# A change to a kernel

A Trainium2 kernel in raw Bass for eight cores. Each change is traced through the code before it is run; then its result is given, and at the end why.

## The inputs

The reference program's inputs, by name, type and shape, before any split over the cores:

~~~text
x: float32 [32, 64, 128]
ctx_1024: float32 [32, 1601, 128]
L0_xattn_Wq: float32 [128, 128]
L0_xattn_bq: float32 [128]
L0_xattn_Wk: float32 [128, 128]
L0_xattn_bk: float32 [128]
L0_xattn_Wv: float32 [128, 128]
L0_xattn_bv: float32 [128]
L0_xattn_Wo: float32 [128, 128]
L0_attn_w_qkv: float32 [128, 384]
L0_attn_b_qkv: float32 [384]
L0_attn_a_q: float32 [8, 16]
L0_attn_b_q: float32 [16, 8]
L0_attn_a_v: float32 [8, 16]
L0_attn_b_v: float32 [16, 8]
L0_attn_w_proj: float32 [128, 128]
L0_attn_b_proj: float32 [128]
L0_ffn_gate_w: float32 [8, 128]
L0_ffn_w1: float32 [8, 512, 128]
L0_ffn_w2: float32 [8, 128, 512]
L0_ffn_w3: float32 [8, 512, 128]
~~~

## The kernel

This version passes the check below. Parts that the changes do not touch are left out, as marked.

~~~python
from contextlib import ExitStack
import concourse.bass as bass
from concourse import mybir
import numpy as np
F32 = mybir.dt.float32
BF16 = mybir.dt.bfloat16
U32 = mybir.dt.uint32
I32 = mybir.dt.int32
ALU = mybir.AluOpType
ACT = mybir.ActivationFunctionType
AX = mybir.AxisListType
CORES = 8
B_ALL, N, C = 32, 64, 128
B = B_ALL // CORES
M = 1601
H, D = 16, 8
T = B * N
TILES = T // 128
PAIRS = H // 2
GROUPS = 2
GP = PAIRS // GROUPS
MT = -(-M // 128)
MPAD = MT * 128
LAST_ROWS = M - 128 * (MT - 1)
K_PART = [0, 1, 2, 0, 1, 0]
Q_PART = [0, 0, 0, 1, 1, 2]
SLOTS = len(K_PART)
ROWS = SLOTS * 2 * D
CUTS = [(0, 402), (402, 400), (802, 400), (1202, 399)]
NCUT = len(CUTS)
UC = GP * NCUT
# ... lines 32 to 42 stand in the diff
KMID_AT_FIRST = {(0, 8): 0, (0, 11): 1, (1, 1): 2, (1, 4): 3}
K1_MID_AT = {2: 0, 3: 1, 4: 2, 5: 3}
V_AT = {2: 0, 4: 1, 6: 2, 8: 3}
L_AT = {(0, 1, 10): 0, (1, 1, 10): 1, (1, 1, 12): 2, (2, 0, 2): 3}
SUMS_AT = {6: 0, 8: 1}
S2_BANKS = 3
QST_AT = 3
# ... lines 50 to 57 stand in the diff
EXPERTS, HID = 8, 512
HT = HID // 128
EPS = 1e-5
ROOT_BITS = float(0x5f3759df)
ROOT_STEPS = 3
ROOT_OPS = 2 + 3 * ROOT_STEPS - 1
SCALE = float(D) ** -0.5
LORA = 2.0
R = 16
BLOCKS = 4
N_FILLS = 6
WARM = 40
ONES_TWICE = 1.0019378662109375
HG = H // BLOCKS
SUM_ROWS = [16 + n % 16 for n in range(32)]
STAGES = ["turn", "q", "k", "v", "s0", "s1", "w0", "w1", "values", "project", "turn again", "gate"]
STAGE = {name: n for n, name in enumerate(STAGES)}
A_FROM = GROUPS * (B // TILES) + 1
STAGE_AT = {"turn": 10, "q": 12, "k": 13, "v": 16, "s0": 18, "s1": 20, "w0": 24, "w1": 25, "values": 27, "project": 29}
READ_LAG = 1
SHARED = STAGES[:5]
OWN_BANK = {"s1": 2, "w0": 0, "w1": 1, "values": 2, "project": 0, "turn again": 1, "gate": 0}
NORM_AT = {1: (0, 4), 2: (31, 32)}
EXP_AT = {"s0": 20, "s1": 22}
SUM_AT = {"s0": 21, "s1": 23}
EARLY_EXPERTS = 8
JOBS = [(e, (0,)) for e in range(EARLY_EXPERTS)] + [(e, (0, 1)) for e in range(EARLY_EXPERTS, EXPERTS)]
JOBS += [(e, (1,)) for e in range(EARLY_EXPERTS)]
UNITS = [(j, at) for j, (e, tiles) in enumerate(JOBS) for at in range(0, HT, HT // len(tiles))]
LAST_UNIT = [max(n for n, (jj, _) in enumerate(UNITS) if jj == j) for j in range(len(JOBS))]
FIRST = [("ident", 128), ("WqT0", 128), ("WkT0", 128), ("bq0", 1), ("bk0", 1), ("block_heads", 2 * GROUPS)]
BASE = [("WqT", C), ("WkT", C), ("bq", 1), ("bk", 1), ("head_rows", 2)]
CROSS = [("WvT", C), ("WoT", C), ("bv", 128), ("WoP", GROUPS * 2 * C)]
SELF = [("wqT", C), ("wvT", C), ("head_block", 128), ("Wp", C), ("WpP", GROUPS * C), ("sbv", 128),
        ("wk", HG * 128), ("sbk", HG), ("sbq", 2), ("gateT", EXPERTS), ("iota", EXPERTS), ("bp", C)]
LORAS = [("aqT", C), ("bbq", C), ("avT", C), ("bbv", C)]
def width(pack):
    return sum(w for _, w in pack)
def column(pack, name):
    at = 0
    for n, w in pack:
        if n == name:
            return slice(at, at + w)
        at += w
INS = {
    "x": (T, C), "ctxT": (B, C, M), "first": (128, width(FIRST)), "base": (128, width(BASE)),
    "cross": (128, width(CROSS)),
    "self": (128, width(SELF)), "lora": (R, width(LORAS)),
    "W1T": (C, EXPERTS, HID), "W3T": (C, EXPERTS, HID), "W2T": (128, EXPERTS, HT, C),
}
def neighbour(b, g, k):
    return divmod(GROUPS * b + g + k, GROUPS)
def k_at(b, g, m):
    return (K_AT if b else K_AT_FIRST).get((g, m)) if b + 2 < B else None
# ... lines 112 to 131 stand in the diff
    return max((i + 1 for i in range(n) if s1_bank(i) == bank), default=0)
def uses():
    out = [("m", 0, 0)]
    for b in range(B):
        for g in range(GROUPS):
            for s in range(MT):
                if (c := k_at(b, g, s)) is not None:
# ... lines 139 to 145 stand in the diff
                if (b, g, s) in L_AT:
                    out.append(("l", 0, L_AT[b, g, s]))
                out += [("a", 0, STAGE[n]) for n in SHARED if STAGE_AT[n] == MT * (GROUPS * b + g - A_FROM) + s]
    out.append(("y", B - 1, 0))
    return out
ORDER = uses()
IN_FRONT = [("k0", 0, 0), ("k0", 0, 1), ("k", 0, 0), ("k", 0, 1), ("k0", 0, 2), ("k", 0, 2), ("k0", 0, 3), ("k", 0, 3)]
IN_FRONT += [("k", 1, c) for c in range(NCUT)] + [("v", 0, 0), ("m", 0, 0)] + [("v", 0, c) for c in range(1, NV)]
IN_RING = [u for u in IN_FRONT if u[0] != "m"]
USE = {u: n for n, u in enumerate(IN_FRONT + [u for u in ORDER if u[0] != "a" and u not in IN_FRONT])}
def front_bank(kind, b, c):
    return 3 + IN_RING.index((kind, b, c)) % 3
def perceiver(nc, t, out):
    ctx = ExitStack()
    def sb(name, shape, dt=F32, where=ctx):
        return where.enter_context(nc.sbuf_tensor(name, shape, dt))
    def sem(name):
        return ctx.enter_context(nc.semaphore(name))
    def wait(eng, s, v):
        if v > 0:
            eng.wait_ge(s, v)
    def unit(b, g):
        return GROUPS * b + g
    def there(b, g=0):
        return 0 <= b < B
    def late(b, g, m):
        return MT * (unit(b, g) - A_FROM) + m
    def stage_at(tile, lag=0):
        for name, at in STAGE_AT.items():
            if at + lag == tile:
                return name
    def norm_tiles(n):
        return range(TILES) if n == 0 else [(n - 1) // 2]
    def norm_columns(n):
        tiles = norm_tiles(n)
# ... lines 181 to 183 left out
    with ctx:
# ... lines 185 to 232 left out
        V2 = sb("V2", [128, B, PAIRS, 32])
# ... lines 234 to 250 left out
        Qst = sb("Qst", [128, B, GROUPS, GP, 128], BF16, where=early)
        Kst = sb("Kst", [128, 2, PAIRS, MPAD], BF16, where=early)
        V = sb("V", [128, 2, MT, PAIRS, 32], where=early)
        P = sb("P", [128, P_SLOTS, 512], where=early)
# ... lines 255 to 289 left out
        ctx_in = [sem(f"ctx_in{n}") for n in range(B)]
# ... lines 291 to 365 left out
        def a_read(k, name):
            return {
                "turn": (ln_ev, 2 * k + 2), "q": (q2_done, k + 1), "k": (k2_done, 2 * k + 2), "v": (v2_done, 2 * k + 2),
                "s0": (c_sub, 2 * k + 1), "s1": (c_sub, 2 * k + 2), "w0": (c_trv, 2 * k + 1), "w1": (c_trv, 2 * k + 2),
                "values": (c_o, k + 1), "project": (x2_done, k + 1), "turn again": (ln_ev, 2 * k + 3),
# ... lines 371 to 381 left out
                eng.wait_ge(root, done + 3 * step + 4)
                eng.tensor_tensor(y, y, t, ALU.mult).then_inc(root if step < ROOT_STEPS - 1 else ln_stat, 1)
            eng.wait_ge(ln_stat, 4 * n + 3)
        block = ctx.enter_context(nc.Block())
        @block.sync
        def _(sp):
            sp.dma_start(x_all[:], t["x"].rearrange("(n p) c -> p n c", p=128)).then_inc(x_in, 16)
            for h, (at, w) in enumerate(HALF):
                sp.dma_start(ctx_of[0][:, at:at + w], t["ctxT"][0, :, at:at + w]).then_inc(ctx0_in[h], 16)
                if h == 0:
                    sp.dma_start(base[:], t["base"]).then_inc(base_in, 16)
            sp.dma_start(ctx_of[1], t["ctxT"][1]).then_inc(ctx_in[1], 16)
            sp.dma_start(cross[:], t["cross"]).then_inc(cross_in, 16)
            def group_rows(g):
                return slice(C // GROUPS * g, C // GROUPS * (g + 1))
            def q_slots():
                for s in range(SLOTS):
                    sp.dma_start(Qall[s:ROWS:SLOTS, :, :], qparts[:, Q_PART[s], :]).then_inc(qall_in, 16)
            def k_slots(b, g, parts=(0, 1, 2)):
                for s in range(SLOTS):
                    if K_PART[s] in parts:
                        sp.dma_start(Kst[s:ROWS:SLOTS, b % 2, GP * g:GP * g + GP, 0:M],
                                     Kpart[group_rows(g), b % 2, K_PART[s], :]).then_inc(kst_in[b % 2][g], 16)
            def k_stack(b):
                sp.wait_ge(klo_done, NCUT * (b + 1))
                for g in range(GROUPS):
                    sp.wait_ge(s2_done, MT * (unit(b - 2, g) + 1))
                    k_slots(b, g)
            sp.wait_ge(split, 4)
            q_slots()
            sp.wait_ge(khi1_done, NCUT)
            k_slots(0, 0, (0,))
            sp.wait_ge(kmid_done, NCUT)
            k_slots(0, 0, (1,))
# ... lines 416 to 424 stand in the diff
            k_slots(1, 0, (2,))
            k_slots(1, 1)
            for done in ones_made:
                sp.wait_ge(done, 1)
            sp.dma_start(Kst[96:99, 1, :, :], Kst[96:99, 0, :, :]).then_inc(ones_in, 16)
            sp.dma_start(selfw[:], t["self"]).then_inc(self_in, 16)
            sp.dma_start(lora[:], t["lora"]).then_inc(self_in, 16)
            sp.wait_ge(bank_full, 1 + USE["v", 0, NV - 1])
            sp.dma_start(ctx_of[3], t["ctxT"][3]).then_inc(ctx_in[3], 16)
            k_stack(2)
            sp.wait_ge(s2_done, MT + 1)
            sp.dma_start(W3T[:], t["W3T"]).then_inc(ffn_in, 16)
            k_stack(3)
            sp.wait_ge(bank_full, 1 + USE["v", 2, NV - 1])
            sp.dma_start(W1T[:], t["W1T"]).then_inc(ffn_in, 16)
            sp.wait_ge(bank_full, 1 + USE["v", B - 1, NV - 1])
            sp.wait_ge(qst_done, GROUPS * B)
            sp.dma_start(W2T[:], t["W2T"]).then_inc(ffn_in, 16)
            for k in range(TILES):
                sp.wait_ge(y_done, 1 + max(j for j, (e, tiles) in enumerate(JOBS) if k in tiles))
                sp.dma_start(out[128 * k:128 * k + 128], x_all[:, k, :]).then_inc(o_out, 16)
            sp.wait_ge(o_out, 16 * TILES)
        @block.gpsimd
        def _(pool):
            fills = [(Kst[0:96, n, :, M:MPAD], 0.0) for n in range(2)]
            fills += [(V[:, n, :, :, 16:32], 1.0) for n in range(2)]
            fills += [(lwq[:].rearrange("p a b c -> p (a b c)"), 0.0), (V2[:].rearrange("p a b c -> p (a b c)"), 0.0)]
            for n, (rows, value) in enumerate(fills):
                nc.gpsimd.memset(rows, value).then_inc(pads, 1)
                pool.wait_ge(pads, n + 1)
            nc.gpsimd.memset(ones_rows(0, 1), ONES_TWICE).then_inc(ones_made[1], 1)
            pool.wait_ge(ones_made[1], 1)
            def k_low(b, c):
                at, w = CUTS[c]
# ... lines 459 to 475 left out
            def divide(b, g):
                u = unit(b, g)
# ... lines 478 to 511 left out
            for b in range(B):
                for c in range(NCUT):
                    if b + 2 < B:
# ... lines 515 to 517 left out
                    if b + 2 < B:
                        k_low(b + 2, c)
                if b == B // TILES:
                    inverse_deviations(pool, 1)
                if b == B - 1:
# ... lines 523 to 525 left out
            divide(B - 1, 1)
# ... lines 527 to 531 left out
        def _(pe):
# ... lines 533 to 539 left out
            def bank(kind, b, c):
# ... lines 541 to 543 left out
                last, bb, cc = ORDER[before]
                if last == "a":
                    pe.wait_ge(*a_read(bb, STAGES[cc]))
# ... lines 547 to 553 left out
                pe.wait_ge(read, of_batch * bb + cc + 1)
            def bank_in_front(kind, b, c):
                before = IN_RING.index((kind, b, c)) - 3
                if before >= 0:
                    last, bb, cc = IN_RING[before]
                    pe.wait_ge({"k0": k0_done, "k": kf_done, "v": v_done}[last], NCUT * bb + cc + 1)
# ... lines 560 to 576 left out
            def v_chunk(b, c):
# ... lines 578 to 584 left out
                for m in range(VT * c, min(VT * c + VT, MT)):
                    w = 128 if m < MT - 1 else LAST_ROWS
# ... lines 587 to 589 left out
            def s1(b, g, n):
                u = unit(b, g)
                j, c = chunk_of(n)
                at, w = CUTS[c]
                number = S1_NUMBER[b, g, n]
                to = ps[:, s1_bank(number), 0:w]
                if b == 0:
                    if n == 0:
                        pe.wait_ge(q0_done, 1)
                    if j == 0:
                        pe.wait_ge(k0_done, c + 1)
                    if number == FIRST_BANKS.index(7):
                        pe.wait_ge(proj_ev, 1)
                    wait(pe, max_done, s1_before(number))
                    block = slice(32 * j, 32 * j + 32)
                    mm(to, Q0[block, g, :], K0[block, at:at + w], start=True, stop=True).then_inc(s1_done, 1)
                    return
                if n == 0:
                    pe.wait_ge(qst_done, u + 1)
                    pe.wait_ge(kst_in[b % 2][g], 16 * SLOTS * (b // 2 + 1))
                wait(pe, max_done, s1_before(number))
                mm(to, Qst[0:ROWS, b, g, j, :], Kst[0:ROWS, b % 2, GP * g + j, at:at + w],
                   start=True, stop=True).then_inc(s1_done, 1)
            def max_to_rows(b, g):
                if b or g:
                    bank("m", b, g)
                pe.wait_ge(nm_chain, 5 * unit(b, g) + 5)
# ... lines 617 to 619 left out
            def s2(b, g, m):
                u = unit(b, g)
# ... lines 622 to 630 left out
                n = MT * u + m
# ... lines 632 to 637 left out
            def av(b, g, m):
                u = unit(b, g)
                if m == 0:
                    pe.wait_ge(v_done, NV * (b + 1))
                    wait(pe, o_read, u)
                    if u == 0:
                        pe.wait_ge(max_done, s1_before(len(S1_NUMBER), 6))
                n = MT * u + m
                pe.wait_ge(exp_done, n + 1)
                w = 128 if m < MT - 1 else LAST_ROWS
                for j in range(GP):
                    last = mm(psO[32 * j:32 * j + 32, 0:128], V[0:w, b % 2, m, GP * g + j, :],
                              P[0:w, n % P_SLOTS, 128 * j:128 * j + 128], start=(m == 0), stop=(m == MT - 1))
                last.then_inc(av_done, 1)
            def project_out(b):
                bank("y", b, 0)
                pe.wait_ge(norm_done, unit(b, 1) + 1)
# ... lines 655 to 665 left out
            def first_s1(g, c):
                for n in range(GP * c, GP * c + GP):
                    s1(0, g, n)
# ... lines 669 to 678 left out
            first_k_chunk(2)
            k_chunk(0, 2)
            first_s1(0, 2)
            first_k_chunk(3)
            k_chunk(0, 3)
            first_s1(0, 3)
            for c in range(NCUT):
                k_chunk(1, c)
            v_chunk(0, 0)
            pe.wait_ge(made, 2)
            max_to_rows(0, 0)
            first_s1(1, 0)
            v_chunk(0, 1)
            v_chunk(0, 2)
            first_s1(1, 1)
            v_chunk(0, 3)
            pe.wait_ge(pads, N_FILLS)
            def into_projections(part):
                bank("l", 0, part)
                if part == 0:
                    mm(psM[:, 0:128], of_cross("bv"), of_cross("WoT"), start=True, stop=True)
                    pe.wait_ge(self_in, 16 * 2)
                    mm(psM[:, 128:256], of_lora("aqT"), of_lora("bbq"), start=True, stop=True)
                    last = mm(psM[:, 256:384], of_lora("avT"), of_lora("bbv"), start=True, stop=True)
                if part == 1:
                    pe.wait_ge(lora_ev, 4)
                    last = mm(psM, of_self("wqT"), lwq[:].rearrange("p a b c -> p (a b c)"), start=True, stop=True)
                if part == 2:
                    mm(psM[:, 0:128], of_self("wvT"), lwv[:], start=True, stop=True)
                    mm(psM[:, 128:256], lwv[:], of_self("sbv"), start=True, stop=True)
                    for a in range(HG):
                        last = mm(psM[:, 256 + 2 * a:258 + 2 * a], lwq[:, a].rearrange("p b c -> p (b c)"),
                                  of_self("sbq"), start=True, stop=True)
                if part == 3:
# ... lines 713 to 739 stand in the diff
                    if (b, g, m) in L_AT:
                        into_projections(L_AT[b, g, m])
                    if name := stage_at(late(b, g, m)):
                        stage(0, name)
            def stage(k, name):
                if k == 0 and name in SHARED:
                    bank("a", 0, STAGE[name])
                elif k == 0:
                    before = [n for n in STAGES[:STAGE[name]] if OWN_BANK.get(n) == OWN_BANK[name]]
                    pe.wait_ge(*(a_read(0, before[-1]) if before else (max_done, len(S1_NUMBER))))
                elif STAGE[name] < 2:
                    pe.wait_ge(max_done, len(S1_NUMBER))
                    pe.wait_ge(x1_done, B)
                else:
                    pe.wait_ge(*a_read(k, STAGES[STAGE[name] - 2]))
                to = a_bank(k, name)
                tokens = slice(128 * k, 128 * k + 128)
                if name == "turn":
                    turn_tiles(2 * k + 1, to)
                elif name in ("q", "k"):
                    pe.wait_ge(ln_ev, 2 * k + 2)
                    w, done = (Wq2[:], q2_pe) if name == "q" else (of_self("wk"), k2_pe)
                    for a in range(HG):
                        last = mm(to[:, 128 * a:128 * a + 128], w[:, 128 * a:128 * a + 128], xnT[:, tokens],
                                  start=True, stop=True)
                    last.then_inc(done, 1)
                elif name == "v":
                    pe.wait_ge(ln_ev, 2 * k + 2)
                    for e in range(2):
                        at = 128 * k + N * e
                        for h in range(2):
                            last = mm(to[N * h:N * h + N, 64 * e:64 * e + 64], xnT[:, at:at + N], Wv2[:, h, :],
                                      start=True, stop=True)
                    last.then_inc(v2_pe, 1)
                elif name in ("s0", "s1"):
                    pe.wait_ge(q2_done, k + 1)
                    pe.wait_ge(k2_done, 2 * k + 2)
                    for i in range(2):
                        r = 32 * (2 * (name == "s1") + i)
# ... lines 779 to 783 left out
                        if i == 0:
                            last.then_inc(c_half, 1)
                            pe.wait_ge(c_half, 2 * k + (name == "s1") + 1)
# ... lines 787 to 793 left out
                elif name == "values":
# ... lines 795 to 804 left out
                    pe.wait_ge(c_o, k + 1)
                    for g in range(GROUPS):
                        last = mm(to[:, 0:128], O2[:, g, :], WpP[:, g, :], start=(g == 0), stop=(g == GROUPS - 1))
                    last.then_inc(c_y, 1)
                elif name == "turn again":
                    turn_tiles(2 * k + 2, to)
                elif name == "gate":
                    pe.wait_ge(ln_ev, 2 * k + 3)
                    mm(to[:, 0:EXPERTS], xnT[:, tokens], of_self("gateT"), start=True, stop=True).then_inc(g_pe, 1)
            def hidden(n, parts=(0, 1)):
                j, at = UNITS[n]
                e, tiles = JOBS[j]
                pe.wait_ge(ln_ev, 2 * tiles[-1] + 3)
                tokens = slice(128 * tiles[0], 128 * tiles[-1] + 128)
                wait(pe, h_done, n - 1)
                w = 128 * len(tiles)
                for which in parts:
                    W = (W1T, W3T)[which]
                    for i in range(512 // w):
                        m = at + i
                        last = mm(ps[:, 1 + 2 * which + n % 2, w * i:w * i + w], W[:, e, 128 * m:128 * m + 128],
                                  xnT[:, tokens], start=True, stop=True)
                    last.then_inc(h_pe, 1)
            def expert_out(j):
                e, tiles = JOBS[j]
                pe.wait_ge(h_done, LAST_UNIT[j] + 1)
                wait(pe, y_done, j - 1)
                w = 128 * len(tiles)
                for k in range(len(tiles)):
                    for m in range(HT):
                        at = w * m + 128 * k
                        last = mm(ps[:, 5 + j % 2, 128 * k:128 * k + 128], hT[:, j % 2, at:at + 128], W2T[:, e, m, :],
                                  start=(m == 0), stop=(m == HT - 1))
                last.then_inc(y_pe, 1)
            for b in range(B):
# ... lines 840 to 847 stand in the diff
            pe.wait_ge(exp_done, MT * GROUPS * B)
            hidden(0)
            hidden(1, (0,))
            project_out(B - 1)
            hidden(1, (1,))
            pe.wait_ge(o_read, GROUPS * B)
            expert_out(0)
            hidden(2)
            expert_out(1)
            hidden(3, (0,))
            stage(1, "turn")
            for name in ("q", "k", "v"):
                stage(1, name)
            hidden(3, (1,))
            stage(1, "s0")
            expert_out(2)
            stage(1, "s1")
            hidden(4)
            expert_out(3)
            hidden(5, (0,))
            stage(1, "w0")
            stage(1, "w1")
            hidden(5, (1,))
            stage(1, "values")
            expert_out(4)
            stage(1, "project")
            hidden(6)
            expert_out(5)
            hidden(7)
            stage(1, "turn again")
            expert_out(6)
            stage(1, "gate")
            expert_out(7)
            for n in range(EARLY_EXPERTS, len(UNITS)):
                hidden(n)
# ... lines 883 to 887 left out
        def _(act):
# ... lines 889 to 918 left out
            def v_in(b, c):
                n = min(VT, MT - VT * c)
                w = 128 if c < NV - 1 else LAST_ROWS
                act.wait_ge(bank_full, USE["v", b, c] + 1)
                if b >= 2 and c == 0:
                    act.wait_ge(av_done, MT * unit(b - 1, 0))
# ... lines 925 to 927 left out
            def exp(b, g, m):
                u = unit(b, g)
                act.wait_ge(s2_done, MT * u + m + 1)
                n = MT * u + m
                wait(act, av_done, n + 1 - P_SLOTS)
                nc.scalar.activation(P[:, n % P_SLOTS, :], psS2[:, n % S2_BANKS, :], ACT.Exp).then_inc(exp_done, 1)
            def rows(b, g):
                act.wait_ge(bank_full, USE["m", b, g] + 1)
                act.wait_ge(qst_done, unit(b, g) + 1)
                nc.scalar.activation(Qst[96:99, b, g, :, :], psM[96:99, :].rearrange("p (j q) -> p j q", j=GP),
                                     ACT.Copy).then_inc(max_rows, 1)
            def read_out(b, g):
                u = unit(b, g)
                act.wait_ge(av_done, MT * u + MT)
# ... lines 942 to 970 left out
            for c in range(NCUT):
                k_high(1, c)
            def keys(k, tiles):
                act.wait_ge(k2_pe, k + 1)
                for a in tiles:
                    last = nc.scalar.activation(K2[:, a, :], a_bank(k, "k")[:, 128 * a:128 * a + 128], ACT.Identity,
                                                bias=of_self("sbk")[:, a:a + 1])
                last.then_inc(k2_done, 1)
            def read(k, name):
                bank = a_bank(k, name)
                if name == "turn":
                    evacuate(2 * k + 1, bank)
                elif name == "k":
                    keys(k, range(HG // 2))
                elif name == "v":
                    act.wait_ge(v2_pe, k + 1)
                    for h in range(2):
                        nc.scalar.activation(V2[N * h:N * h + N, 2 * k:2 * k + 2, :, D * h:D * h + D],
                                             bank[N * h:N * h + N, 0:128].rearrange("p (b a d) -> p b a d", b=2, d=D),
                                             ACT.Copy).then_inc(v2_done, 1)
                elif name in ("w0", "w1") and k:
                    half = int(name == "w1")
                    act.wait_ge(c_tr, 2 * k + half + 1)
                    nc.scalar.activation(P2T[:, half, :], bank, ACT.Copy).then_inc(c_trv, 1)
                elif name == "values" and k:
                    act.wait_ge(c_av, k + 1)
                    nc.scalar.activation(O2[:].rearrange("p g q -> p (g q)"), bank[:, 0:GROUPS * 128], ACT.Copy)\
                      .then_inc(c_o, 1)
                elif name == "turn again" and k:
                    evacuate(2 * k + 2, bank)
            def weights(n):
                act.wait_ge(c_sub, n + 1)
                nc.scalar.activation(P2[:, n % 2, :], P2[:, n % 2, :], ACT.Exp).then_inc(c_exp, 1)
            for b in range(B):
# ... lines 1005 to 1013 stand in the diff
                            k_middle(1, K1_MID_AT[m])
                        if (c := k_at(b, g, m)) is not None:
                            k_in(b + 2, c)
                        if g == 1 and m in V_AT and b + 1 < B:
                            v_in(b + 1, V_AT[m])
                        if L_AT.get((b, g, m)) == 1:
                            act.wait_ge(bank_full, USE["l", 0, 1] + 1)
                            nc.scalar.activation(Wq2[:], psM, ACT.Copy).then_inc(wq2_done, 1)
                        tile = late(b, g, m)
                        if name := stage_at(tile, READ_LAG):
                            read(0, name)
                        if stage_at(tile, READ_LAG + 1) == "k":
                            keys(0, range(HG // 2, HG))
                        for n, at in enumerate(EXP_AT.values()):
                            if at == tile:
                                weights(n)
            def gate(n):
                act.wait_ge(h_pe, 2 * n + 1)
                wait(act, h_done, n - 1)
                nc.scalar.activation(sil[:, n % 2, :], ps[:, 1 + n % 2, :], ACT.Tanh, scale=0.5).then_inc(h_sil, 1)
            def best(k):
                act.wait_ge(g_chain, 10 * k + 4)
                nc.scalar.activation(tw[:, 1, k:k + 1], tw[:, 0, k:k + 1], ACT.Exp).then_inc(g_exp, 1)
            read_out(B - 1, 1)
            gate(0)
            best(0)
            gate(1)
            gate(2)
            read(1, "turn")
            gate(3)
            read(1, "k")
            keys(1, range(HG // 2, HG))
            read(1, "v")
            weights(2)
# ... lines 1048 to 1052 left out
            read(1, "values")
# ... lines 1054 to 1061 left out
        def _(dve):
# ... lines 1063 to 1120 left out
            def chunk_max(b, g, n):
                j, c = chunk_of(n)
                number = S1_NUMBER[b, g, n]
                dve.wait_ge(s1_done, number + 1)
                v.tensor_reduce(mxc[:, g, j, c:c + 1], ps[:, s1_bank(number), 0:CUTS[c][1]], AX.X, ALU.max)\
                 .then_inc(max_done, 1)
            def split_max(b, g):
                u = unit(b, g)
                dve.wait_ge(max_done, S1_NUMBER[b, g, UC - 1] + 1)
                v.tensor_reduce(nmf[:, g, :], mxc[:, g, :, :], AX.X, ALU.max, negate=True).then_inc(nm_chain, 1)
                dve.wait_ge(nm_chain, 5 * u + 1)
                v.tensor_copy(nmp[:, g, :, 0], nmf[:, g, :]).then_inc(nm_chain, 1)
                dve.wait_ge(nm_chain, 5 * u + 2)
                v.tensor_tensor(nmf[:, g, :], nmf[:, g, :], nmp[:, g, :, 0], ALU.subtract).then_inc(nm_chain, 1)
                dve.wait_ge(nm_chain, 5 * u + 3)
                v.tensor_copy(nmp[:, g, :, 1], nmf[:, g, :]).then_inc(nm_chain, 1)
                dve.wait_ge(nm_chain, 5 * u + 4)
                v.tensor_tensor(nmp[:, g, :, 2], nmf[:, g, :], nmp[:, g, :, 1], ALU.subtract).then_inc(nm_chain, 1)
            def sums_up(b, g, half):
                u = unit(b, g)
                dve.wait_ge(o_read, u + 1)
                if half == 0:
                    v.stream_shuffle(den[:, g, :], O[:, g, :], SUM_ROWS).then_inc(den_done, 1)
                dve.wait_ge(den_done, 3 * u + 1)
                columns = den[:, g, N * half:N * half + N]
                v.reciprocal(columns, columns).then_inc(den_done, 1)
            def residual(b):
                dve.wait_ge(bank_full, USE["y", b, 0] + 1)
                dve.wait_ge(bo_done, 2)
                r = N * (b % 2)
                x = x_all[r:r + N, b // 2, :]
                v.tensor_tensor(x, psM[r:r + N, 0:C], x, ALU.add).then_inc(x1_done, 1)
            first_queries()
            queries()
            for n in range(UC):
                chunk_max(0, 0, n)
# ... lines 1157 to 1163 stand in the diff
                dve.wait_ge(bank_full, USE["l", 0, part] + 1)
                if part == 0:
                    v.tensor_copy(bo[:], psM[:, 0:128]).then_inc(bo_done, 1)
                    v.tensor_tensor(lw[:], psM[:, 128:384].rearrange("p (a c) -> p a c", a=2),
                                    of_self("head_block").unsqueeze(1).broadcast_to((128, 2, 128)), ALU.mult)\
                     .then_inc(lora_ev, 1)
                    dve.wait_ge(bo_done, 1)
                    v.tensor_tensor(x_all[:], x_all[:], bo[:].unsqueeze(1).broadcast_to((128, TILES, C)), ALU.add)\
                     .then_inc(bo_done, 1)
                    dve.wait_ge(lora_ev, 1)
                    v.scalar_tensor_tensor(lwv[:], lw[:, 1, :], LORA, ident, ALU.mult, ALU.add).then_inc(lora_ev, 1)
                    v.scalar_tensor_tensor(lw[:, 0, :], lw[:, 0, :], LORA, ident, ALU.mult, ALU.add).then_inc(lora_ev, 1)
                    dve.wait_ge(lora_ev, 3)
                    v.tensor_copy(lwq[:, :, :, 0:D], lw[:, 0, :].rearrange("p (i a d) -> p a i d", i=BLOCKS, d=D))\
                     .then_inc(lora_ev, 1)
                if part == 2:
                    v.tensor_copy(Wv2[:].rearrange("p h (a d) -> p h a d", d=D),
                                  psM[:, 0:128].rearrange("p (a h d) -> p h a d", h=2, d=D)).then_inc(lora_ev, 1)
                    v.tensor_copy(bv2[:], psM[:, 128:256]).then_inc(lora_ev, 1)
                    v.tensor_scalar(SBQ2[:], psM[:, 256:256 + 2 * HG].rearrange("p (a k) -> p a k", k=2)[:, :, 0], SCALE,
                                    None, ALU.mult).then_inc(lora_ev, 1)
                if part == 3:
                    v.tensor_tensor(bo2[:], psM[:, 0:C], of_self("bp"), ALU.add).then_inc(lora_ev, 1)
            def add_bias(k):
                dve.wait_ge(ln_stat, 4 * (2 * k + 1) + 4)
                v.tensor_tensor(x_all[:, k, :], x_all[:, k, :], bo2[:], ALU.add).then_inc(bo_done, 1)
            def read(k, name):
                bank = a_bank(k, name)
                if name == "q":
                    dve.wait_ge(q2_pe, k + 1)
                    v.scalar_tensor_tensor(Q2[:], bank.rearrange("p (a t) -> p a t", a=HG), SCALE,
                                           SBQ2[:].unsqueeze(2).broadcast_to((128, HG, 128)), ALU.mult, ALU.add)\
                     .then_inc(q2_done, 1)
                elif name in ("s0", "s1"):
                    half = int(name == "s1")
                    n = 2 * k + half
                    dve.wait_ge(c_s, n + 1)
                    scores = bank.rearrange("p (a k) -> p a k", k=N)
                    v.tensor_reduce(nm2[:, half, :], scores, AX.X, ALU.max, negate=True).then_inc(c_max, 1)
                    dve.wait_ge(c_max, n + 1)
                    wait(dve, c_tr, 2 * k)
                    v.tensor_tensor(P2[:, half, :].rearrange("p (a k) -> p a k", k=N), scores,
                                    nm2[:, half, :].unsqueeze(2).broadcast_to((128, 8, N)), ALU.add).then_inc(c_sub, 1)
                elif name in ("w0", "w1") and k == 0:
                    half = int(name == "w1")
                    dve.wait_ge(c_tr, half + 1)
                    v.tensor_copy(P2T[:, half, :], bank).then_inc(c_trv, 1)
                elif name == "turn again" and k == 0:
                    dve.wait_ge(ln_tr, 3)
                    v.tensor_copy(xnT[:, 0:128], bank[:, 0:128]).then_inc(ln_ev, 1)
                elif name == "values" and k == 0:
                    dve.wait_ge(c_av, 1)
                    v.tensor_copy(O2[:].rearrange("p g q -> p (g q)"), bank[:, 0:GROUPS * 128]).then_inc(c_o, 1)
                elif name == "project":
                    dve.wait_ge(c_y, k + 1)
                    dve.wait_ge(bo_done, 3 + k)
                    v.tensor_tensor(x_all[:, k, :], bank[:, 0:C], x_all[:, k, :], ALU.add).then_inc(x2_done, 1)
            def sums(n):
                dve.wait_ge(c_exp, n + 1)
                wait(dve, c_norm, n - 1)
                v.tensor_reduce(den2[:, n % 2, :], P2[:, n % 2, :].rearrange("p (a k) -> p a k", k=N), AX.X, ALU.add)\
                 .then_inc(c_sum, 1)
                dve.wait_ge(c_sum, 2 * n + 1)
                v.reciprocal(den2[:, n % 2, :], den2[:, n % 2, :]).then_inc(c_sum, 1)
            def step(b, g):
                prev = neighbour(b, g, -1)
                todo = s1_chunks(b, g)
                for m in range(MT):
                    tile = late(b, g, m)
# ... lines 1233 to 1242 stand in the diff
                        query_stack(b + 1, g)
                    if (c := k_middle_at(b, g, m)) is not None:
                        k_middle(b + 2, c)
                    if g == 0 and m == Y_AT + 1 and b:
                        residual(b - 1)
                    if L_AT.get((b, g, m), 1) != 1:
                        into_projections(L_AT[b, g, m])
                    for n, at in NORM_AT.items():
                        if at[0] == tile:
                            statistics(n)
                        if at[1] == tile:
                            if n == 2:
                                inverse_deviations(dve, n)
                            norm_rows(n)
                            if n % 2:
                                add_bias((n - 1) // 2)
                    for n, at in enumerate(SUM_AT.values()):
                        if at == tile:
                            sums(n)
            def best_two(k):
                done = 10 * k
                dve.wait_ge(g_pe, k + 1)
                v.tensor_copy(gs[:, k, :], a_bank(k, "gate")[:, 0:EXPERTS]).then_inc(g_chain, 1)
                dve.wait_ge(g_chain, done + 1)
                v.max(top[:, k, :], gs[:, k, :]).then_inc(g_chain, 1)
                dve.wait_ge(g_chain, done + 2)
                v.max_index(topi[:, k, :], top[:, k, :], gs[:, k, :]).then_inc(g_chain, 1)
                dve.wait_ge(g_chain, done + 3)
                v.tensor_copy(topf[:, k, :], topi[:, k, :])
                v.tensor_tensor(tw[:, 0, k:k + 1], top[:, k, 1:2], top[:, k, 0:1], ALU.subtract).then_inc(g_chain, 1)
            def combine(k):
                done = 10 * k
                dve.wait_ge(g_exp, k + 1)
                v.tensor_scalar(tw[:, 2, k:k + 1], tw[:, 1, k:k + 1], 1.0, None, ALU.add).then_inc(g_chain, 1)
                dve.wait_ge(g_chain, done + 5)
# ... lines 1278 to 1281 left out
                for n, c in enumerate((comb, comb2)):
                    last = v.tensor_tensor(c[:, k, :], of_self("iota"), topf[:, k, n:n + 1].broadcast_to((128, EXPERTS)),
# ... lines 1284 to 1303 left out
            def add_expert(j):
# ... lines 1305 to 1307 left out
                for n, k in enumerate(tiles):
                    last = v.scalar_tensor_tensor(x_all[:, k, :], ps[:, 5 + j % 2, 128 * n:128 * n + 128],
                                                  comb[:, k, e:e + 1], x_all[:, k, :], ALU.mult, ALU.add)
                last.then_inc(y_done, 1)
            for b in range(B):
# ... lines 1313 to 1315 left out
            for half in range(2):
                sums_up(B - 1, 1, half)
            best_two(0)
            product(0)
            residual(B - 1)
# ... lines 1321 to 1331 left out
            read(1, "s1")
# ... lines 1333 to 1356 left out
def kernel(**inputs):
# ... lines 1358 to 1405 left out
    ctxT = a["ctx_1024"].reshape(CORES, B, M, C).transpose(0, 1, 3, 2)
# ... lines 1407 to 1417 left out
~~~

## The check

Each version is built for the chip and then run in the instruction-level simulator with its race detector on. The run must end, and the outputs must be finite and agree with the reference within bounds. A version can fail by a data race, a semaphore race, a deadlock, NaN or inf, wrong values, a read of memory that it has not written, or a refusal by the build. The simulator fills memory that was never written with NaN and refuses most reads of bytes that still belong to an earlier tile.

## Change 1, to the kernel above

~~~diff
--- before.py
+++ after.py
@@ -32,11 +32,16 @@
 HALVES = 2
 HC = NCUT // HALVES
 HALF = [(CUTS[HC * h][0], sum(w for _, w in CUTS[HC * h:HC * h + HC])) for h in range(HALVES)]
-S1_AT = [1, 1, 1, 1, 2, 1, 1, 1, 0, 1, 2, 2, 2]
-S1_AHEAD = UC // 2
-S1_AT_LAST = [2, 2, 2, 2, 1, 1, 1, 1, 1, 1, 1, 1, 0]
-S1_AT_FIRST = [0, 3, 0, 3, 2, 0, 1, 1, 1, 1, 1, 2, 1]
-M_AT = 9
+S1_AT = [[0, 2, 0, 2, 0, 2, 0, 2, 0, 0, 0, 0, 0],
+         [0, 0, 2, 2, 2, 2, 2, 2, 2, 2, 0, 1, 1],
+         [1, 2, 1, 2, 1, 2, 1, 2, 2, 1, 1, 1, 1],
+         [1, 2, 1, 1, 2, 1, 2, 1, 1, 2, 1, 2, 1],
+         [1, 1, 1, 2, 1, 1, 2, 1, 1, 2, 1, 2, 2],
+         [1, 1, 1, 1, 2, 1, 1, 1, 0, 1, 2, 2, 2],
+         [2, 2, 1, 1, 1, 1, 0, 0, 0, 0, 0, 0, 0],
+         [0] * 13]
+S1_AHEAD = {1: UC // 2, 2: 0, 3: 2, 4: 4, 5: 6, 6: 8, 7: 8}
+M_AT = [10, 11, 10, 10, 9, 9, 8]
 K_AT = {(0, 0): 0, (0, 4): 1, (0, 8): 2, (1, 0): 3}
 KMID_AT = {(0, 3): 0, (0, 7): 1, (1, 0): 2, (1, 5): 3}
 K_AT_FIRST = {(0, 5): 0, (0, 8): 1, (0, 11): 2, (1, 1): 3}
@@ -50,8 +55,9 @@
 FIRST_BANKS = [0, 1, 2, 6, 7]
 NEXT_BANKS = [0, 1, 2, 6]
 S1_BANKS = [0, 1, 2]
-AV_LAG = 4
-P_SLOTS = AV_LAG + 2
+AV_AT = {5: range(4), 9: range(4, 8), MT + 1: range(8, MT)}
+READ_OUT_AT = 3
+P_SLOTS = 6
 Y_AT = 11
 VT = 4
 NV = -(-MT // VT)
@@ -112,20 +118,22 @@
 def k_middle_at(b, g, m):
     return (KMID_AT if b else KMID_AT_FIRST).get((g, m)) if b + 2 < B else None
 def s1_chunks(b, g):
-    chunks = [(*neighbour(b, g, 1), n) for n in range(S1_AHEAD, UC)]
-    chunks += [(*neighbour(b, g, 2), n) for n in range(S1_AHEAD)]
-    return [(bb, gg, n) if bb < B else None for bb, gg, n in chunks]
+    u = GROUPS * b + g
+    chunks = [(*neighbour(b, g, 1), n) for n in range(S1_AHEAD[u + 1], UC)] if u + 1 in S1_AHEAD else []
+    return chunks + [(*neighbour(b, g, 2), n) for n in range(S1_AHEAD.get(u + 2, 0))]
 def s1_at(b, g):
-    return {(0, 0): S1_AT_FIRST, (B - 1, 0): S1_AT_LAST}.get((b, g), S1_AT)
+    return S1_AT[GROUPS * b + g]
+def m_at(b, g):
+    return M_AT[GROUPS * b + g] if GROUPS * b + g < len(M_AT) else None
 def s1_order():
-    order = [(0, 0, n) for n in range(UC)] + [(0, 1, n) for n in range(S1_AHEAD)]
+    order = [(0, 0, n) for n in range(UC)] + [(0, 1, n) for n in range(S1_AHEAD[1])]
     for b in range(B):
         for g in range(GROUPS):
-            order += [c for c in s1_chunks(b, g) if c]
+            order += s1_chunks(b, g)
     return order
 S1_NUMBER = {c: n for n, c in enumerate(s1_order())}
 def s1_bank(n):
-    banks = FIRST_BANKS if n < UC else NEXT_BANKS if n < UC + S1_AHEAD else S1_BANKS
+    banks = FIRST_BANKS if n < UC else NEXT_BANKS if n < UC + S1_AHEAD[1] else S1_BANKS
     return banks[n % len(banks)]
 def s1_before(n, bank=None):
     bank = s1_bank(n) if bank is None else bank
@@ -139,7 +147,7 @@
                     out.append(("k", b + 2, c))
                 if g == 1 and s in V_AT and b + 1 < B:
                     out.append(("v", b + 1, V_AT[s]))
-                if s == M_AT and (g == 0 or b + 1 < B):
+                if s == m_at(b, g):
                     out.append(("m", b + g, 1 - g))
                 if g == 0 and s == Y_AT and b:
                     out.append(("y", b - 1, 0))
@@ -416,9 +424,9 @@
             sp.wait_ge(klo_done, NCUT)
             k_slots(0, 0, (2,))
             sp.dma_start(ctx_of[2], t["ctxT"][2]).then_inc(ctx_in[2], 16)
+            k_slots(0, 1)
             sp.wait_ge(khi1_done, 2 * NCUT)
             k_slots(1, 0, (0,))
-            k_slots(0, 1)
             sp.wait_ge(kmid_done, 2 * NCUT)
             k_slots(1, 0, (1,))
             sp.wait_ge(klo_done, 2 * NCUT)
@@ -713,27 +721,24 @@
                     pe.wait_ge(lora_ev, 7)
                     last = mm(psM[:, 0:128], bv2[:], of_self("Wp"), start=True, stop=True)
                 last.then_inc(bank_full, 1)
-            def lagging(b, g, m):
-                n = MT * unit(b, g) + m - AV_LAG
-                if n >= 0:
-                    av(*divmod(n // MT, GROUPS), n % MT)
+            def values(b, g, m):
+                for n in AV_AT.get(m, ()):
+                    av(b, g, n)
             def step(b, g):
-                nxt = neighbour(b, g, 1)
+                prev, nxt = neighbour(b, g, -1), neighbour(b, g, 1)
                 todo = s1_chunks(b, g)
                 for m in range(MT):
                     s2(b, g, m)
-                    if m != AV_LAG:
-                        lagging(b, g, m)
                     for _ in range(s1_at(b, g)[m]):
-                        if chunk := todo.pop(0):
-                            s1(*chunk)
+                        s1(*todo.pop(0))
                     if (c := k_at(b, g, m)) is not None:
                         k_chunk(b + 2, c)
                     if g == 1 and m in V_AT and b + 1 < B:
                         v_chunk(b + 1, V_AT[m])
-                    if m == AV_LAG:
-                        lagging(b, g, m)
-                    if m == M_AT and there(*nxt):
+                    if there(*prev):
+                        values(*prev, MT + m)
+                    values(b, g, m)
+                    if m == m_at(b, g):
                         max_to_rows(*nxt)
                     if g == 0 and m == Y_AT and b:
                         project_out(b - 1)
@@ -840,8 +845,7 @@
                 for g in range(GROUPS):
                     step(b, g)
             stage(0, "turn again")
-            for m in range(MT, MT + AV_LAG):
-                lagging(B - 1, 1, m)
+            values(B - 1, 1, MT + 1)
             stage(0, "gate")
             pe.wait_ge(ffn_in, 16 * 3)
             pe.wait_ge(max_done, len(S1_NUMBER))
@@ -1005,9 +1009,9 @@
                 for g in range(GROUPS):
                     for m in range(MT):
                         prev, nxt = neighbour(b, g, -1), neighbour(b, g, 1)
-                        if m == AV_LAG and there(*prev):
+                        if m == READ_OUT_AT and there(*prev):
                             read_out(*prev)
-                        if m == M_AT + 1 and there(*nxt):
+                        if m - 1 == m_at(b, g):
                             rows(*nxt)
                         exp(b, g, m)
                         if (b, g) == (0, 0) and m in K1_MID_AT:
@@ -1157,7 +1161,7 @@
             split_max(0, 0)
             dve.wait_ge(qall_in, 16 * SLOTS)
             query_stack(0, 0)
-            for n in range(S1_AHEAD):
+            for n in range(S1_AHEAD[1]):
                 chunk_max(0, 1, n)
             query_stack(0, 1)
             def into_projections(part):
@@ -1233,10 +1237,10 @@
                     if name := stage_at(tile, READ_LAG):
                         read(0, name)
                     for _ in range(s1_at(b, g)[m]):
-                        if chunk := todo.pop(0):
-                            chunk_max(*chunk)
-                            if chunk[2] == UC - 1:
-                                split_max(*chunk[:2])
+                        chunk = todo.pop(0)
+                        chunk_max(*chunk)
+                        if chunk[2] == UC - 1:
+                            split_max(*chunk[:2])
                     if m in SUMS_AT and there(*prev):
                         sums_up(*prev, SUMS_AT[m])
                     if m == QST_AT and b + 1 < B:
~~~

### Trace

1. Inventory of the diff, in order.
 - `S1_AT` becomes a table of eight rows, `S1_AHEAD` a dict and `M_AT` a list. They place s1 chunks (banks 0-2 inside the steps) and the max row (psM).
 - `AV_AT`, `READ_OUT_AT = 3` and `P_SLOTS = 6` replace `AV_LAG`. They touch P slots, psO, `av_done` and `o_read`.
 - `s1_chunks`, `s1_at`, `m_at`, `s1_order` and `s1_bank` follow the new tables.
 - `uses()` now tests `s == m_at(b, g)`, which changes the order of psM users, `ORDER` and `USE`.
 - SP issues `k_slots(0, 1)` earlier (Kpart, Kst, `kst_in[0][1]`).
 - PE `step` uses `values`, and the tail issues `values(B - 1, 1, MT + 1)`.
 - ACT moves `read_out` to m=3 and `rows` to m_at+1.
 - DVE pops chunks without the None test.

2. Constants: B=4, MT=13, GP=4, NCUT=4, UC=16, units u=0..7 with (b,g)=divmod(u,2). Do the rows of `S1_AT` match the chunk lists?
 - u=0: 8+0=8, row sum 8. u=1: 16+2=18, row 18. u=2: 14+4=18, row 18. u=3: 12+6=18, row 18.
 - u=4: 10+8=18, row 18. u=5: 8+8=16, row 16. u=6: 8+0=8, row 8. u=7: empty, row zero.
 - No pop meets an empty list and no chunk is left over. PE and DVE walk the same list.

3. Is each unit's max ready before its row is transposed? `max_to_rows` waits `nm_chain, 5 * unit + 5`, and `split_max` follows chunk 15. Chunk 15 of unit u+1 falls at m=7, 9, 8, 8, 7, 6, 5 for u=0..6. `M_AT` is 10, 11, 10, 10, 9, 9, 8. Each is later, so this wait can be met.

4. P slots: exp n waits `av_done >= n - 5`, and s2 reuses three banks, so its needed exp is taken as n-3 (the exact wait line is left out).
 - At m=5, av 0-3 need exp 0-3, and exp 3 needs nothing.
 - At m=9, s2(9) needs exp 6, which needs av_done 1. Then av 4-7 need exp 7, which needs av_done 2.
 - In the next unit at m=1 (n=14), s2 needs exp 11, which needs av_done 6; 8 are done. av 8-12 need exp 12, which needs 7.
 - Middle unit u=3 repeats this with 39 added. The last exp, 103, needs 98; av_done is 91+8=99 by m=9 of u=7. The tail issues the final five.
 - The circle does not close here.

5. psO: `wait(pe, o_read, u)` stands before av 0 at m=5. ACT reads out at m=3 on `av_done >= MT*u+MT`, reached by PE at m=1. DVE `sums_up` comes at m=6. `v_in` for b>=2 waits `av_done, MT * unit(b - 1, 0)`, reached at m=1 of that unit, which is before the ACT call in the unit after it. These are ordered.

6. SP: the moved `k_slots(0, 1)` reads batch 0 parts 0, 1 and 2. `khi1_done`, `kmid_done` and `klo_done` at NCUT precede it, with six DMAs giving 96 on `kst_in[0][1]` as before. Readers wait for the full 96, so partial increments do no harm.

7. Banks 0-2 late in the run: s1 chunks end at u=6, m=5. The `s1` stage (tile 20, u=6 m=7) waits `max_done, len(S1_NUMBER)`. That total is reachable by then.

8. psM is used in the order k, v, m, y, l, a within one m, so every pair that lands close together needs a look.
 - u=0: k at 5 and 8, m at 10, k at 11. ACT runs `rows` at m=11, ahead of `exp(11)` and `k_in`. PE's k chunk at 11 can therefore proceed.
 - u=1: `L_AT` has `(0, 1, 10): 0`, then m at 11. Part 0 is read by DVE at m=10, before it needs anything from the m=11 row.
 - u=2: m at 10, y at 11. ACT runs `rows` at m=11 before its exp, so `project_out` gets its bank.
 - u=3 is (1,1). `M_AT[3]` is 10, and `L_AT` has `(1, 1, 10): 1`. Both fall in the same m.

9. Which reader frees psM between those two at u=3? PE order at m=10 is `max_to_rows(*nxt)` with nxt=(2,0), then `into_projections(L_AT[b, g, m])` with part 1. `uses()` appends ("m",2,0) and then ("l",0,1), so the predecessor of l part 1 is the m use. `bank("l", 0, 1)` ends in `pe.wait_ge(read, of_batch * bb + cc + 1)`. The table selecting `read` is left out, but the only psM reader of an m use is `rows`, which increments `max_rows`. With two per batch the value is 2*2+0+1=5, exactly the fifth `rows` call, `rows(2, 0)`.

10. When does ACT issue `rows(2, 0)`? The guard is `if m - 1 == m_at(b, g)`, so it is at m=11 of u=3. What does ACT do at m=10 first? After `exp(1, 1, 10)` it meets `if L_AT.get((b, g, m)) == 1: act.wait_ge(bank_full, USE["l", 0, 1] + 1)`. That needs PE's `last.then_inc(bank_full, 1)` of part 1.

11. Can another instruction break the circle? PE is stopped at `max_rows >= 5` with four rows calls done (units 0-3). ACT is stopped at `bank_full`, whose next increment is the blocked part 1 itself, since ("m",2,0) supplied only the one before it. No other engine is seen to increment either semaphore. The Trainium skill's "Debugging Trainium Hangs" page names an unsatisfiable set of semaphore waits as a usual kernel-level hang. Under the old values m stood at 9, so `rows` ran at the start of ACT's m=10, before the wait on l part 1. The circle is new.

12. Is there any earlier stop? V uses at u=3 (2, 4, 6, 8), K at m=0 and s1 for unit 5 from m=9 all have their suppliers ahead. `lora_ev, 4` for part 1 comes from part 0 at u=1. Of the remaining places, u=4 (l at 2, m at 9, y at 11), u=5 (m 9, turn 10) and u=6 (s0 18, m at tile 21) have readers in time.

13. Weighing: step counts, P slots, psO and the SP move hold. The meeting of the max row and projection part 1 at (1,1), m=10 stops PE and ACT on each other on every schedule. The one unseen line is PE's choice of semaphore; were that wait absent, psM would be overwritten unread, but the call form printed makes the wait the expected case. The forecast is a deadlock in unit 3.

Verdict before the run: it deadlocks (chance of passing: 3 in 100).

### Result

The version deadlocked.

~~~text
DeadlockException: Deadlock detected!
simulate(): machine quiescent with 19 timeline(s) still parked — deadlock:
  core 0 I-1261: parked on SemWait { wait: SyncWait { sync_type: semaphore, id: 149, ant_name: Some("max_rows"), wait_mode: sem_ge_imm, wait_value: Some(5), wait_reg: None }, receive_overhead_ns: 12 }
  core 0 I-129: parked on SemWait { wait: SyncWait { sync_type: semaphore, id: 150, ant_name: Some("s2_done"), wait_mode: sem_ge_imm, wait_value: Some(52), wait_reg: None }, receive_overhead_ns: 0 }
  core 0 I-2739: parked on SemWait { wait: SyncWait { sync_type: semaphore, id: 143, ant_name: Some("bank_full"), wait_mode: sem_ge_imm, wait_value: Some(40), wait_reg: None }, receive_overhead_ns: 8 }
  core 0 I-298: parked on SemWait { wait: SyncWait { sync_type: semaphore, id: 154, ant_name: Some("den_done"), wait_mode: sem_ge_imm, wait_value: Some(12), wait_reg: None }, receive_overhead_ns: 35 }
  core 0 I-3331: parked on SemWait { wait: SyncWait { sync_type: semaphore, id: 146, ant_name: Some("s1_done"), wait_mode: sem_ge_imm, wait_value: Some(84), wait_reg: None }, receive_overhead_ns: 7 }
[cut]
~~~

## Trying a fix

Steps 8 to 11 found this circle. `max_rows` 5 is PE's wait before projection part 1; `bank_full` 40 is ACT's `USE["l", 0, 1] + 1` at (1, 1), m=10, ahead of `rows(2, 0)`. `M_AT[3] = 10` sets it off. The message is cut. The row must precede m=10.

~~~diff
--- before.py
+++ after.py
@@ -42,5 +42,5 @@
          [0] * 13]
 S1_AHEAD = {1: UC // 2, 2: 0, 3: 2, 4: 4, 5: 6, 6: 8, 7: 8}
-M_AT = [10, 11, 10, 10, 9, 9, 8]
+M_AT = [10, 11, 10, 9, 9, 9, 8]
 K_AT = {(0, 0): 0, (0, 4): 1, (0, 8): 2, (1, 0): 3}
 KMID_AT = {(0, 3): 0, (0, 7): 1, (1, 0): 2, (1, 5): 3}
~~~

PE now fills the unit 4 max row at m=9 of unit 3, and ACT runs `rows(2, 0)` at m=10 before its wait for part 1. Chunk 15 of unit 4 comes at m=8, so its maximum is ready; V chunk 3 at m=8 leaves psM in time. The order of psM users and `USE` stay the same. The remaining risk is a later fault in units 4 to 7 or the tail that the stop hid. Chance of passing: 88 in 100.

The patched version passed the check.

The run confirms that the repair ends the stop in unit 3 and that no later fault showed; the patched version was not run on a chip. It cures the circle by a change of place and adds no wait. It gives up one step between chunk 15 and that transpose. "The row must precede m=10" is too strong: by the printed order, part 1 at (1, 1), m=11 would also follow `rows(2, 0)`. That placement was not run.

## Why change 1 failed

The rule comes from the code: a wait must be suppliable by an engine that is not itself held, at or before the supplying call, by the waiter, either directly or through other engines.

The old scalar `M_AT = 9` protected these lines. It kept the max row one m ahead of the `L_AT` entry `(1, 1, 10): 1`, and ACT calls `rows` before that m's wait for part 1.

A chip would hang too. The skill's page on debugging hangs lists unsatisfiable semaphore waits as a cause.

The trace in hindsight. Steps 8 to 11 decided it, and they hold. Step 9 rested on left-out lines for the semaphore that frees an m use and for the value of `of_batch`; the message supports its reading by naming that semaphore with the forecast value. Step 13 is wrong to call PE's choice of semaphore the one unseen line: `of_batch` and the exp wait of step 4 were unseen too.

Step 4's exp wait inside `s2` also rests on left-out lines. The result does not settle it directly, but the patched version passed with the same `AV_AT` and `P_SLOTS`.

To carry over. When a schedule table moves one user of a shared PSUM bank, list, for each step, the bank's next user and the step at which the reader's engine frees it. Check that this engine does not wait on that next user first.
